# A change to a kernel

A Trainium2 kernel in Tile for eight cores. Each change is traced through the code before it is run; then its result is given, and at the end why.

## The inputs

From the reference program:

~~~python
kernel_name = 'mk_flamingo_gated_d1_seqx_r4_ee75bf'
~~~

The reference program's inputs, by name, type and shape, before any split over the cores:

~~~text
x: bfloat16 [4, 1024, 256]
ctx_1024: bfloat16 [4, 154, 256]
g_xattn: bfloat16 [1]
g_ffn: bfloat16 [1]
L0_xattn_wq: bfloat16 [16, 256, 16]
L0_xattn_bq: bfloat16 [16, 16]
L0_xattn_wk: bfloat16 [16, 256, 16]
L0_xattn_bk: bfloat16 [16, 16]
L0_xattn_wv: bfloat16 [16, 256, 16]
L0_xattn_bv: bfloat16 [16, 16]
L0_xattn_wo: bfloat16 [256, 256]
L0_xattn_bo: bfloat16 [256]
L0_ffn_router_w: bfloat16 [256, 16]
L0_ffn_expert_bias: bfloat16 [16]
L0_ffn_shared_w1: bfloat16 [1, 256, 1024]
L0_ffn_shared_w2: bfloat16 [1, 256, 1024]
L0_ffn_shared_w3: bfloat16 [1, 1024, 256]
L0_ffn_routed_w1: bfloat16 [16, 256, 256]
L0_ffn_routed_w2: bfloat16 [16, 256, 256]
L0_ffn_routed_w3: bfloat16 [16, 256, 256]
~~~

## The kernel

This version passes the check below.

~~~python
import concourse.bass as bass
import concourse.tile as tile
from concourse import mybir
from concourse.kernels.custom_comms.mesh import tile_mesh_allgather_device
BF = mybir.dt.bfloat16
F32 = mybir.dt.float32
F16 = mybir.dt.float16
U16 = mybir.dt.uint16
ALU = mybir.AluOpType
ACTF = mybir.ActivationFunctionType
AX = mybir.AxisListType
PSUM = bass.MemoryType.PSUM
NK = 154
GH = 4
GK = GH * NK
CS = 124
NCH = 5
def input_shard_spec():
    return {
        "x": (("core_a", "core_b"), "hbm", None),
        "ctx_1024": (("core_a", "core_b"), None, None),
    }
def kernel(tc, ins, outs):
    nc = tc.nc
    out = outs[0]
    with (
        tc.sbuf_pool(name="const", bufs=1) as cp,
        tc.sbuf_pool(name="act", bufs=1) as ap,
        tc.sbuf_pool(name="work", bufs=2) as wp,
    ):
        x_sb = cp.tile([128, 4, 256], BF, name="x_sb")
        nc.sync.dma_start(out=x_sb[:], in_=ins["x"][:, :, :].rearrange("b (t p) d -> p (b t) d", p=128))
        ctx_sb = cp.tile([77, 2, 256], BF, name="ctx_sb")
        nc.scalar.dma_start(out=ctx_sb[:], in_=ins["ctx_1024"][:, :, :].rearrange("b (t p) d -> p (b t) d", p=77))
        wqkv = cp.tile([128, 3, 2, 16, 16], BF, name="wqkv")
        for i, n in enumerate(["wq", "wk", "wv"]):
            for c in range(2):
                eng = [nc.sync, nc.scalar][c]
                eng.dma_start(out=wqkv[:, i, c], in_=ins["L0_xattn_" + n][:, c * 128:(c + 1) * 128, :].rearrange("h p d -> p h d"))
        bqv = cp.tile([128, 2, 2], BF, name="bqv")
        for i, n in enumerate(["bq", "bv"]):
            nc.gpsimd.dma_start(out=bqv[:, i], in_=ins["L0_xattn_" + n][:, :].flatten().rearrange("(c p) -> p c", p=128))
        gx = cp.tile([128, 2], BF, name="gx")
        nc.gpsimd.dma_start(out=gx[:, 0:1], in_=ins["g_xattn"][:].partition_broadcast(128))
        nc.gpsimd.dma_start(out=gx[:, 1:2], in_=ins["g_ffn"][:].partition_broadcast(128))
        bo_b = cp.tile([128, 256], BF, name="bo_b")
        nc.gpsimd.dma_start(out=bo_b[:], in_=ins["L0_xattn_bo"][:].partition_broadcast(128))
        eb_b = cp.tile([128, 16], BF, name="eb_b")
        nc.gpsimd.dma_start(out=eb_b[:], in_=ins["L0_ffn_expert_bias"][:].partition_broadcast(128))
        wo_sb = cp.tile([128, 2, 256], BF, name="wo_sb")
        nc.sync.dma_start(out=wo_sb[:], in_=ins["L0_xattn_wo"][:, :].rearrange("(c p) d -> p c d", p=128))
        rw_sb = cp.tile([128, 2, 16], BF, name="rw_sb")
        nc.sync.dma_start(out=rw_sb[:], in_=ins["L0_ffn_router_w"][:, :].rearrange("(c p) d -> p c d", p=128))
        sw1 = cp.tile([128, 2, 1024], BF, name="sw1")
        sw2 = cp.tile([128, 2, 1024], BF, name="sw2")
        sw3 = cp.tile([128, 8, 256], BF, name="sw3")
        nc.sync.dma_start(out=sw1[:], in_=ins["L0_ffn_shared_w1"][:, :, :].rearrange("n (c p) h -> p (n c) h", p=128))
        nc.sync.dma_start(out=sw2[:], in_=ins["L0_ffn_shared_w2"][:, :, :].rearrange("n (c p) h -> p (n c) h", p=128))
        nc.sync.dma_start(out=sw3[:], in_=ins["L0_ffn_shared_w3"][:, :, :].rearrange("n (c p) h -> p (n c) h", p=128))
        rw1 = cp.tile([128, 16, 2, 256], BF, name="rw1")
        rw2 = cp.tile([128, 16, 2, 256], BF, name="rw2")
        rw3 = cp.tile([128, 16, 2, 256], BF, name="rw3")
        for e0 in range(0, 16, 4):
            for t, n in ((rw1, "w1"), (rw2, "w2"), (rw3, "w3")):
                nc.sync.dma_start(out=t[:, e0:e0 + 4], in_=ins["L0_ffn_routed_" + n][e0:e0 + 4].rearrange("e (c p) h -> p e c h", p=128))
        ident = cp.tile([128, 128], BF, name="ident")
        nc.gpsimd.memset(ident[:], 0.0)
        nc.gpsimd.affine_select(out=ident[:], in_=ident[:], compare_op=ALU.not_equal, fill=1.0, base=0,
                                pattern=[[-1, 128]], channel_multiplier=1)
        identh = cp.tile([128, 128], F16, name="identh")
        nc.vector.tensor_copy(out=identh[:], in_=ident[:])
        mK = cp.tile([128, GH, NK], BF, name="mK")
        nc.gpsimd.memset(mK[:], 1.0)
        for hf in range(2):
            sl = mK[hf * 64:(hf + 1) * 64]
            nc.gpsimd.affine_select(out=sl, in_=sl, compare_op=ALU.is_ge, fill=0.0, base=0,
                                    pattern=[[-16, GH], [0, NK]], channel_multiplier=1)
            nc.gpsimd.affine_select(out=sl, in_=sl, compare_op=ALU.is_ge, fill=0.0, base=15,
                                    pattern=[[16, GH], [0, NK]], channel_multiplier=-1)
        mV = cp.tile([128, NCH, GH, 17], BF, name="mV")
        nc.gpsimd.memset(mV[:], 1.0)
        nc.gpsimd.affine_select(out=mV[:], in_=mV[:], compare_op=ALU.is_ge, fill=0.0, base=0,
                                pattern=[[CS, NCH], [-NK, GH], [0, 17]], channel_multiplier=1)
        nc.gpsimd.affine_select(out=mV[:], in_=mV[:], compare_op=ALU.is_ge, fill=0.0, base=NK - 1,
                                pattern=[[-CS, NCH], [NK, GH], [0, 17]], channel_multiplier=-1)
        tg = cp.tile([128, 2], F32, name="tg")
        nc.scalar.activation(tg[:], gx[:], ACTF.Tanh)
        xb = cp.tile([128, 4, 256], F32, name="xb")
        tbo = cp.tile([128, 256], F32, name="tbo")
        nc.gpsimd.tensor_scalar(out=tbo[:], in0=bo_b[:], scalar1=tg[:, 0:1], scalar2=None, op0=ALU.mult)
        for t in range(4):
            nc.gpsimd.tensor_tensor(out=xb[:, t], in0=x_sb[:, t], in1=tbo[:], op=ALU.add)
        mhalf = cp.tile([128, 1], F32, name="mhalf")
        nc.gpsimd.memset(mhalf[:], -0.5)
        def layernorm(src, dst, t):
            st = wp.tile([128, 6], F32, name="st")
            mv = wp.tile([128, 2], F32, name="mv")
            nc.vector.bn_stats(out=st[:], in_=src)
            nc.vector.bn_aggr(out=mv[:], in_=st[:])
            rs = wp.tile([128, 1], F32, name="rs")
            nc.vector.tensor_scalar(out=rs[:], in0=mv[:, 1:2], scalar1=1e-5, scalar2=None, op0=ALU.add)
            nc.gpsimd.tensor_tensor(out=rs[:], in0=rs[:], in1=mhalf[:], op=ALU.pow)
            nc.vector.tensor_scalar(out=dst, in0=src, scalar1=mv[:, 0:1], scalar2=rs[:], op0=ALU.subtract, op1=ALU.mult)
        x1 = ap.tile([128, 4, 256], F32, name="x1")
        with (
            tc.psum_pool(name="psA", bufs=2) as pA,
            tc.psum_pool(name="psS", bufs=2) as pS,
        ):
            cT = ap.tile([128, 2, 2, NK], F16, name="cT")
            cmean = ap.tile([128, 2], F32, name="cmean")
            cmb = ap.tile([128, 2], BF, name="cmb")
            for c in range(2):
                pt = pA.tile([128, 2, 78], BF, name="pa")
                for k in range(2):
                    nc.tensor.transpose(pt[:, k, 0:77], ctx_sb[:, k, c * 128:(c + 1) * 128], ident[:77, :77])
                sm = wp.tile([128, 1], F32, name="sm")
                nc.vector.tensor_reduce(out=sm[:], in_=pt[:, :, 0:77], axis=AX.XY, op=ALU.add)
                nc.vector.tensor_scalar(out=cmean[:, c:c + 1], in0=sm[:], scalar1=1.0 / NK, scalar2=None, op0=ALU.mult)
                nc.vector.tensor_scalar(out=cT[:, c].rearrange("p r (t k) -> p r t k", t=2), in0=pt[:, :, 0:77].unsqueeze(1).to_broadcast([128, 2, 2, 77]),
                                        scalar1=cmean[:, c:c + 1], scalar2=None, op0=ALU.subtract)
            nc.vector.tensor_copy(out=cmb[:], in_=cmean[:])
            wq = wqkv[:, 0].rearrange("p c h d -> p c (h d)")
            wk = wqkv[:, 1].rearrange("p c h d -> p c (h d)")
            wv = wqkv[:, 2].rearrange("p c h d -> p c (h d)")
            Kb = ap.tile([128, 2, GH, NK], F16, name="Kb")
            for m in range(2):
                pk = pA.tile([128, NK], F32, name="pa")
                for c in range(2):
                    nc.tensor.matmul(pk[:], lhsT=wk[:, c, m * 128:(m + 1) * 128], rhs=cT[:, c, 0], start=c == 0, stop=c == 1)
                nc.vector.tensor_tensor(out=Kb[:, m], in0=pk[:].unsqueeze(1).to_broadcast([128, GH, NK]), in1=mK[:], op=ALU.mult)
            Kf = Kb[:].rearrange("p m h k -> p m (h k)")
            vb = ap.tile([128, 2], F32, name="vb")
            pvb = pA.tile([128, 2], F32, name="pa")
            for m in range(2):
                for c in range(2):
                    nc.tensor.matmul(pvb[:, m:m + 1], lhsT=wv[:, c, m * 128:(m + 1) * 128], rhs=cmb[:, c:c + 1], start=c == 0, stop=c == 1)
            nc.vector.tensor_tensor(out=vb[:], in0=pvb[:], in1=bqv[:, 1], op=ALU.add)
            Vb = ap.tile([128, NCH, 4, GH, 17], BF, name="Vb")
            cTf = cT[:].rearrange("p c r k -> p c (r k)")
            for ch in range(NCH):
                rows = min(CS, GK - ch * CS)
                pv = pA.tile([128, 256], F32, name="pa")
                k0 = (ch * CS) % NK
                for c in range(2):
                    nc.tensor.matmul(pv[:rows], lhsT=cTf[:, c, k0:k0 + rows], rhs=wv[:, c], start=c == 0, stop=c == 1)
                nc.vector.tensor_tensor(
                    out=Vb[:rows, ch, :, :, 0:16], in0=pv[:rows].rearrange("p (g j d) -> p g j d", g=4, j=GH),
                    in1=mV[:rows, ch, :, 0:16].unsqueeze(1).to_broadcast([rows, 4, GH, 16]), op=ALU.mult)
                nc.gpsimd.tensor_copy(out=Vb[:, ch, :, :, 16:17], in_=mV[:, ch, :, 16:17].unsqueeze(1).to_broadcast([128, 4, GH, 1]))
            xnT = ap.tile([128, 2, 512], F16, name="xnT")
            for t in range(4):
                xn = wp.tile([128, 256], F16, name="xn")
                layernorm(x_sb[:, t], xn[:], t)
                pt = pA.tile([128, 2, 128], F16, name="pa")
                for c in range(2):
                    nc.tensor.transpose(pt[:, c], xn[:, c * 128:(c + 1) * 128], identh[:])
                nc.vector.tensor_copy(out=xnT[:, :, t * 128:(t + 1) * 128], in_=pt[:])
            qT = ap.tile([128, 2, 512], F16, name="qT")
            bqf = ap.tile([128, 2], F32, name="bqf")
            nc.vector.tensor_copy(out=bqf[:], in_=bqv[:, 0])
            for m in range(2):
                pq = pA.tile([128, 512], F32, name="pa")
                for c in range(2):
                    nc.tensor.matmul(pq[:], lhsT=wq[:, c, m * 128:(m + 1) * 128], rhs=xnT[:, c], start=c == 0, stop=c == 1)
                nc.scalar.activation(qT[:, m], pq[:], ACTF.Identity, bias=bqf[:, m:m + 1])
            for hf in range(2):
                q0 = hf * 256
                on = [wp.tile([128, 256], BF, name=f"on{i}") for i in range(2)]
                for g in range(4):
                    m, r0 = g // 2, (g % 2) * 64
                    ps = pS.tile([128, NCH, 256], F32, name="ps")
                    for ch in range(NCH):
                        rows = min(CS, GK - ch * CS)
                        nc.tensor.matmul(ps[:rows, ch], lhsT=Kf[r0:r0 + 64, m, ch * CS:ch * CS + rows],
                                         rhs=qT[r0:r0 + 64, m, q0:q0 + 256], start=True, stop=True)
                    pT = wp.tile([128, NCH, 256], BF, name="pT")
                    nc.scalar.activation(pT[:CS, :4], ps[:CS, :4], ACTF.Exp, scale=0.25)
                    nc.scalar.activation(pT[:120, 4], ps[:120, 4], ACTF.Exp, scale=0.25)
                    po = pA.tile([128, 2, GH, 17], F32, name="pa")
                    for t in range(2):
                        for ch in range(NCH):
                            rows = min(CS, GK - ch * CS)
                            nc.tensor.matmul(po[:, t].rearrange("p j d -> p (j d)"), lhsT=pT[:rows, ch, t * 128:(t + 1) * 128],
                                             rhs=Vb[:rows, ch, g].rearrange("p j d -> p (j d)"), start=ch == 0, stop=ch == NCH - 1)
                    rc = wp.tile([128, 2, GH, 1], F32, name="rc")
                    nc.vector.reciprocal(out=rc[:], in_=po[:, :, :, 16:17])
                    for t in range(2):
                        nc.vector.tensor_tensor(out=on[t][:, g * 64:(g + 1) * 64].rearrange("p (j d) -> p j d", j=GH),
                                                in0=po[:, t, :, 0:16], in1=rc[:, t].to_broadcast([128, GH, 16]), op=ALU.mult)
                for t in range(2):
                    tt = hf * 2 + t
                    pt = pA.tile([128, 2, 128], BF, name="pa")
                    cxT = wp.tile([128, 2, 128], BF, name="cxT")
                    for c in range(2):
                        nc.tensor.transpose(pt[:, c], on[t][:, c * 128:(c + 1) * 128], ident[:])
                        nc.vector.tensor_scalar(out=cxT[:, c], in0=pt[:, c], scalar1=vb[:, c:c + 1], scalar2=None, op0=ALU.add)
                    py = pA.tile([128, 256], F32, name="pa")
                    for c in range(2):
                        nc.tensor.matmul(py[:], lhsT=cxT[:, c], rhs=wo_sb[:, c], start=c == 0, stop=c == 1)
                    nc.vector.scalar_tensor_tensor(out=x1[:, tt], in0=py[:], scalar=tg[:, 0:1], in1=xb[:, tt], op0=ALU.mult, op1=ALU.add)
        xT = ap.tile([128, 2, 512], F16, name="xT")
        gates = ap.tile([128, 4, 16], F32, name="gates")
        with tc.psum_pool(name="psB", bufs=2) as pB:
            for t in range(4):
                xn = wp.tile([128, 256], F16, name="xn2")
                layernorm(x1[:, t], xn[:], t)
                pt = pB.tile([128, 2, 128], F16, name="pb")
                for c in range(2):
                    nc.tensor.transpose(pt[:, c], xn[:, c * 128:(c + 1) * 128], identh[:])
                nc.vector.tensor_copy(out=xT[:, :, t * 128:(t + 1) * 128], in_=pt[:])
                pl = pB.tile([128, 16], F32, name="pl")
                for c in range(2):
                    nc.tensor.matmul(pl[:], lhsT=xT[:, c, t * 128:(t + 1) * 128], rhs=rw_sb[:, c], start=c == 0, stop=c == 1)
                sc = wp.tile([128, 16], F32, name="sc")
                nc.scalar.activation(sc[:], pl[:], ACTF.Tanh, scale=0.5)
                nc.vector.tensor_scalar(out=sc[:], in0=sc[:], scalar1=0.5, scalar2=0.5, op0=ALU.mult, op1=ALU.add)
                sel = wp.tile([128, 16], F32, name="sel")
                nc.vector.tensor_tensor(out=sel[:], in0=sc[:], in1=eb_b[:], op=ALU.add)
                mx = wp.tile([128, 8], F32, name="mx")
                nc.vector.max(out=mx[:], in_=sel[:])
                nc.vector.scalar_tensor_tensor(out=gates[:, t], in0=sel[:], scalar=mx[:, 1:2], in1=sc[:], op0=ALU.is_ge, op1=ALU.mult)
        acc = ap.tile([128, 4, 256], F32, name="acc")
        with (
            tc.psum_pool(name="psH", bufs=2) as pH,
            tc.psum_pool(name="psY", bufs=2) as pY,
        ):
            def hidden(w1s, w2s, dst):
                pa = pH.tile([128, 512], F32, name="ha")
                pb = pH.tile([128, 512], F32, name="hb")
                for c in range(2):
                    nc.tensor.matmul(pa[:], lhsT=w1s[c], rhs=xT[:, c], start=c == 0, stop=c == 1)
                for c in range(2):
                    nc.tensor.matmul(pb[:], lhsT=w2s[c], rhs=xT[:, c], start=c == 0, stop=c == 1)
                s = wp.tile([128, 512], BF, name="s")
                nc.scalar.activation(s[:], pa[:], ACTF.Silu)
                nc.vector.tensor_tensor(out=dst, in0=pb[:], in1=s[:], op=ALU.mult)
            hs = ap.tile([128, 8, 512], BF, name="hs")
            for k in range(8):
                hidden([sw1[:, c, k * 128:(k + 1) * 128] for c in range(2)], [sw2[:, c, k * 128:(k + 1) * 128] for c in range(2)], hs[:, k])
            for t in range(4):
                py = pY.tile([128, 256], F32, name="py")
                for k in range(8):
                    nc.tensor.matmul(py[:], lhsT=hs[:, k, t * 128:(t + 1) * 128], rhs=sw3[:, k], start=k == 0, stop=k == 7)
                nc.vector.tensor_copy(out=acc[:, t], in_=py[:])
            for e in range(16):
                he = wp.tile([128, 2, 512], BF, name="he")
                for k in range(2):
                    hidden([rw1[:, e, c, k * 128:(k + 1) * 128] for c in range(2)], [rw2[:, e, c, k * 128:(k + 1) * 128] for c in range(2)], he[:, k])
                for t in range(4):
                    py = pY.tile([128, 256], F32, name="py")
                    for k in range(2):
                        nc.tensor.matmul(py[:], lhsT=he[:, k, t * 128:(t + 1) * 128], rhs=rw3[:, e, k], start=k == 0, stop=k == 1)
                    nc.vector.scalar_tensor_tensor(out=acc[:, t], in0=py[:], scalar=gates[:, t, e:e + 1], in1=acc[:, t], op0=ALU.mult, op1=ALU.add)
        fin = ap.tile([128, 4, 256], BF, name="fin")
        for t in range(4):
            nc.vector.scalar_tensor_tensor(out=fin[:, t], in0=acc[:, t], scalar=tg[:, 1:2], in1=x1[:, t], op0=ALU.mult, op1=ALU.add)
        every = ap.tile([128, 8, 1024], BF, name="every")
        tile_mesh_allgather_device(tc, every[:], fin[:].rearrange("p t d -> p (t d)"), "R p f -> S p R f", replica_groups=[list(range(8))])
        o2 = out[:, :, :].rearrange("b (r t p) d -> p (b r) t d", p=128, t=4)
        for r in range(8):
            [nc.sync, nc.scalar][r % 2].dma_start(out=o2[:, r], in_=every[:, r].rearrange("p (t d) -> p t d", t=4))
~~~

## The check

Each version is built for the chip and then run in the instruction-level simulator with its race detector on. The run must end, and the outputs must be finite and agree with the reference within bounds. A version can fail by a data race, a semaphore race, a deadlock, NaN or inf, wrong values, a read of memory that it has not written, or a refusal by the build. The simulator fills memory that was never written with NaN and refuses most reads of bytes that still belong to an earlier tile. Tile gives a tile its slot at its first write; tiles of one tag take their slots in the order in which the code first writes them, while other ready work may be reordered; a deadlock over slots is found when the kernel is built.

## Change 1, to the kernel above

~~~diff
--- before.py
+++ after.py
@@ -1,11 +1,14 @@
 import concourse.bass as bass
 import concourse.tile as tile
 from concourse import mybir
+from concourse.bass_types import dram_disjoint_views
 from concourse.kernels.custom_comms.mesh import tile_mesh_allgather_device
 BF = mybir.dt.bfloat16
 F32 = mybir.dt.float32
 F16 = mybir.dt.float16
 U16 = mybir.dt.uint16
+I16 = mybir.dt.int16
+I32 = mybir.dt.int32
 ALU = mybir.AluOpType
 ACTF = mybir.ActivationFunctionType
 AX = mybir.AxisListType
@@ -15,6 +18,8 @@
 GK = GH * NK
 CS = 124
 NCH = 5
+NT = 23
+XW = 264
 def input_shard_spec():
     return {
         "x": (("core_a", "core_b"), "hbm", None),
@@ -27,6 +32,7 @@
         tc.sbuf_pool(name="const", bufs=1) as cp,
         tc.sbuf_pool(name="act", bufs=1) as ap,
         tc.sbuf_pool(name="work", bufs=2) as wp,
+        tc.tile_pool(name="dram", bufs=1, space=bass.MemoryType.DRAM) as dp,
     ):
         x_sb = cp.tile([128, 4, 256], BF, name="x_sb")
         nc.sync.dma_start(out=x_sb[:], in_=ins["x"][:, :, :].rearrange("b (t p) d -> p (b t) d", p=128))
@@ -57,12 +63,13 @@
         nc.sync.dma_start(out=sw1[:], in_=ins["L0_ffn_shared_w1"][:, :, :].rearrange("n (c p) h -> p (n c) h", p=128))
         nc.sync.dma_start(out=sw2[:], in_=ins["L0_ffn_shared_w2"][:, :, :].rearrange("n (c p) h -> p (n c) h", p=128))
         nc.sync.dma_start(out=sw3[:], in_=ins["L0_ffn_shared_w3"][:, :, :].rearrange("n (c p) h -> p (n c) h", p=128))
-        rw1 = cp.tile([128, 16, 2, 256], BF, name="rw1")
-        rw2 = cp.tile([128, 16, 2, 256], BF, name="rw2")
-        rw3 = cp.tile([128, 16, 2, 256], BF, name="rw3")
+        w12 = cp.tile([128, 16, 2, 2, 256], BF, name="w12")
+        w3 = cp.tile([128, 16, 2, 256], BF, name="w3")
         for e0 in range(0, 16, 4):
-            for t, n in ((rw1, "w1"), (rw2, "w2"), (rw3, "w3")):
-                nc.sync.dma_start(out=t[:, e0:e0 + 4], in_=ins["L0_ffn_routed_" + n][e0:e0 + 4].rearrange("e (c p) h -> p e c h", p=128))
+            for j in range(2):
+                for e in range(e0, e0 + 4):
+                    nc.sync.dma_start(out=w12[:, e, :, j], in_=ins["L0_ffn_routed_w%d" % (j + 1)][e].rearrange("(c p) h -> p c h", p=128))
+            nc.sync.dma_start(out=w3[:, e0:e0 + 4], in_=ins["L0_ffn_routed_w3"][e0:e0 + 4].rearrange("e (c p) h -> p e c h", p=128))
         ident = cp.tile([128, 128], BF, name="ident")
         nc.gpsimd.memset(ident[:], 0.0)
         nc.gpsimd.affine_select(out=ident[:], in_=ident[:], compare_op=ALU.not_equal, fill=1.0, base=0,
@@ -104,7 +111,8 @@
         x1 = ap.tile([128, 4, 256], F32, name="x1")
         with (
             tc.psum_pool(name="psA", bufs=2) as pA,
-            tc.psum_pool(name="psS", bufs=2) as pS,
+            tc.psum_pool(name="psS", bufs=4) as pS,
+            tc.psum_pool(name="psO", bufs=1) as pO,
         ):
             cT = ap.tile([128, 2, 2, NK], F16, name="cT")
             cmean = ap.tile([128, 2], F32, name="cmean")
@@ -122,13 +130,14 @@
             wq = wqkv[:, 0].rearrange("p c h d -> p c (h d)")
             wk = wqkv[:, 1].rearrange("p c h d -> p c (h d)")
             wv = wqkv[:, 2].rearrange("p c h d -> p c (h d)")
-            Kb = ap.tile([128, 2, GH, NK], F16, name="Kb")
+            Kb = ap.tile([128, 2, CS * NCH], F16, name="Kb")
+            nc.gpsimd.memset(Kb[:, :, GK:], 0.0)
             for m in range(2):
                 pk = pA.tile([128, NK], F32, name="pa")
                 for c in range(2):
                     nc.tensor.matmul(pk[:], lhsT=wk[:, c, m * 128:(m + 1) * 128], rhs=cT[:, c, 0], start=c == 0, stop=c == 1)
-                nc.vector.tensor_tensor(out=Kb[:, m], in0=pk[:].unsqueeze(1).to_broadcast([128, GH, NK]), in1=mK[:], op=ALU.mult)
-            Kf = Kb[:].rearrange("p m h k -> p m (h k)")
+                nc.vector.tensor_tensor(out=Kb[:, m, 0:GK].rearrange("p (h k) -> p h k", h=GH), in0=pk[:].unsqueeze(1).to_broadcast([128, GH, NK]), in1=mK[:], op=ALU.mult)
+            Kf = Kb
             vb = ap.tile([128, 2], F32, name="vb")
             pvb = pA.tile([128, 2], F32, name="pa")
             for m in range(2):
@@ -138,7 +147,7 @@
             Vb = ap.tile([128, NCH, 4, GH, 17], BF, name="Vb")
             cTf = cT[:].rearrange("p c r k -> p c (r k)")
             for ch in range(NCH):
-                rows = min(CS, GK - ch * CS)
+                rows = CS
                 pv = pA.tile([128, 256], F32, name="pa")
                 k0 = (ch * CS) % NK
                 for c in range(2):
@@ -168,18 +177,20 @@
                 on = [wp.tile([128, 256], BF, name=f"on{i}") for i in range(2)]
                 for g in range(4):
                     m, r0 = g // 2, (g % 2) * 64
-                    ps = pS.tile([128, NCH, 256], F32, name="ps")
+                    pT = wp.tile([128, NCH, 256], BF, name="pT")
                     for ch in range(NCH):
-                        rows = min(CS, GK - ch * CS)
-                        nc.tensor.matmul(ps[:rows, ch], lhsT=Kf[r0:r0 + 64, m, ch * CS:ch * CS + rows],
+                        rows = CS
+                        if ch % 2 == 0:
+                            ps = pS.tile([128, 2, 256], F32, name="big")
+                        nc.tensor.matmul(ps[:rows, ch % 2], lhsT=Kf[r0:r0 + 64, m, ch * CS:ch * CS + rows],
                                          rhs=qT[r0:r0 + 64, m, q0:q0 + 256], start=True, stop=True)
-                    pT = wp.tile([128, NCH, 256], BF, name="pT")
-                    nc.scalar.activation(pT[:CS, :4], ps[:CS, :4], ACTF.Exp, scale=0.25)
-                    nc.scalar.activation(pT[:120, 4], ps[:120, 4], ACTF.Exp, scale=0.25)
+                        if ch % 2 == 1 or ch == NCH - 1:
+                            c0, n = ch - ch % 2, ch % 2 + 1
+                            nc.scalar.activation(pT[:CS, c0:c0 + n], ps[:CS, 0:n], ACTF.Exp, scale=0.25)
                     po = pA.tile([128, 2, GH, 17], F32, name="pa")
                     for t in range(2):
                         for ch in range(NCH):
-                            rows = min(CS, GK - ch * CS)
+                            rows = CS
                             nc.tensor.matmul(po[:, t].rearrange("p j d -> p (j d)"), lhsT=pT[:rows, ch, t * 128:(t + 1) * 128],
                                              rhs=Vb[:rows, ch, g].rearrange("p j d -> p (j d)"), start=ch == 0, stop=ch == NCH - 1)
                     rc = wp.tile([128, 2, GH, 1], F32, name="rc")
@@ -198,62 +209,154 @@
                     for c in range(2):
                         nc.tensor.matmul(py[:], lhsT=cxT[:, c], rhs=wo_sb[:, c], start=c == 0, stop=c == 1)
                     nc.vector.scalar_tensor_tensor(out=x1[:, tt], in0=py[:], scalar=tg[:, 0:1], in1=xb[:, tt], op0=ALU.mult, op1=ALU.add)
-        xT = ap.tile([128, 2, 512], F16, name="xT")
-        gates = ap.tile([128, 4, 16], F32, name="gates")
-        with tc.psum_pool(name="psB", bufs=2) as pB:
-            for t in range(4):
-                xn = wp.tile([128, 256], F16, name="xn2")
-                layernorm(x1[:, t], xn[:], t)
-                pt = pB.tile([128, 2, 128], F16, name="pb")
-                for c in range(2):
-                    nc.tensor.transpose(pt[:, c], xn[:, c * 128:(c + 1) * 128], identh[:])
+            xs_d = dp.tile([NT * 128, XW], F16, name="xs_d")
+            views = dram_disjoint_views(xs_d[:], 8)
+            zt = cp.tile([128, NT, XW], F16, name="zt")
+            nc.gpsimd.memset(zt[:], 0.0)
+            nc.sync.dma_start(out=xs_d[:].rearrange("(j p) w -> p j w", p=128), in_=zt[:])
+            xg = ap.tile([128, 4, 2, XW], F16, name="xg")
+            nc.gpsimd.memset(xg[:, :, :, 256:], 0.0)
+            meta = xg[:].bitcast(F32)
+            iot = cp.tile([128, 512], I16, name="iot")
+            nc.gpsimd.iota(iot[:], pattern=[[1, 512]], base=0, channel_multiplier=0)
+            ioe = cp.tile([128, 16], F32, name="ioe")
+            nc.vector.tensor_copy(out=ioe[:], in_=iot[:, 0:16])
+            ioj = cp.tile([1, NT], F32, name="ioj")
+            nc.vector.tensor_copy(out=ioj[:], in_=iot[0:1, 0:NT])
+            th4 = cp.tile([128, 4], F32, name="th4")
+            nc.vector.tensor_scalar(out=th4[:], in0=iot[:, 0:4], scalar1=128.0, scalar2=None, op0=ALU.mult)
+            tok = cp.tile([128, 4], I32, name="tok")
+            nc.gpsimd.iota(tok[:], pattern=[[128, 4]], base=0, channel_multiplier=1)
+            for k in range(2):
+                nc.vector.tensor_copy(out=meta[:, :, k, 129], in_=tok[:])
+            tri = cp.tile([128, 128], BF, name="tri")
+            nc.gpsimd.memset(tri[:], 1.0)
+            nc.gpsimd.affine_select(out=tri[:], in_=tri[:], compare_op=ALU.is_gt, fill=0.0, base=0,
+                                    pattern=[[1, 128]], channel_multiplier=-1)
+            ones = cp.tile([128, 128], BF, name="ones")
+            nc.gpsimd.memset(ones[:], 1.0)
+            xT = ap.tile([128, 2, 512], F16, name="xT")
+            pl = pA.tile([128, 4, 16], F32, name="pa")
+            for t in range(4):
+                layernorm(x1[:, t], xg[:, t, 0, 0:256], t)
+                nc.gpsimd.tensor_copy(out=xg[:, t, 1, 0:256], in_=xg[:, t, 0, 0:256])
+                pt = pS.tile([128, 2, 128], F16, name="big")
+                for c in range(2):
+                    nc.tensor.transpose(pt[:, c], xg[:, t, 0, c * 128:(c + 1) * 128], identh[:])
                 nc.vector.tensor_copy(out=xT[:, :, t * 128:(t + 1) * 128], in_=pt[:])
-                pl = pB.tile([128, 16], F32, name="pl")
-                for c in range(2):
-                    nc.tensor.matmul(pl[:], lhsT=xT[:, c, t * 128:(t + 1) * 128], rhs=rw_sb[:, c], start=c == 0, stop=c == 1)
-                sc = wp.tile([128, 16], F32, name="sc")
-                nc.scalar.activation(sc[:], pl[:], ACTF.Tanh, scale=0.5)
-                nc.vector.tensor_scalar(out=sc[:], in0=sc[:], scalar1=0.5, scalar2=0.5, op0=ALU.mult, op1=ALU.add)
-                sel = wp.tile([128, 16], F32, name="sel")
-                nc.vector.tensor_tensor(out=sel[:], in0=sc[:], in1=eb_b[:], op=ALU.add)
-                mx = wp.tile([128, 8], F32, name="mx")
-                nc.vector.max(out=mx[:], in_=sel[:])
-                nc.vector.scalar_tensor_tensor(out=gates[:, t], in0=sel[:], scalar=mx[:, 1:2], in1=sc[:], op0=ALU.is_ge, op1=ALU.mult)
-        acc = ap.tile([128, 4, 256], F32, name="acc")
-        with (
-            tc.psum_pool(name="psH", bufs=2) as pH,
-            tc.psum_pool(name="psY", bufs=2) as pY,
-        ):
-            def hidden(w1s, w2s, dst):
-                pa = pH.tile([128, 512], F32, name="ha")
-                pb = pH.tile([128, 512], F32, name="hb")
-                for c in range(2):
-                    nc.tensor.matmul(pa[:], lhsT=w1s[c], rhs=xT[:, c], start=c == 0, stop=c == 1)
-                for c in range(2):
-                    nc.tensor.matmul(pb[:], lhsT=w2s[c], rhs=xT[:, c], start=c == 0, stop=c == 1)
+                for c in range(2):
+                    nc.tensor.matmul(pl[:, t], lhsT=xT[:, c, t * 128:(t + 1) * 128], rhs=rw_sb[:, c], start=c == 0, stop=c == 1)
+            sc = ap.tile([128, 4, 16], F32, name="sc")
+            nc.scalar.activation(sc[:], pl[:], ACTF.Tanh, scale=0.5)
+            nc.vector.tensor_scalar(out=sc[:], in0=sc[:], scalar1=0.5, scalar2=0.5, op0=ALU.mult, op1=ALU.add)
+            sel = ap.tile([128, 4, 16], F32, name="sel")
+            nc.vector.tensor_tensor(out=sel[:], in0=sc[:], in1=eb_b[:].unsqueeze(1).to_broadcast([128, 4, 16]), op=ALU.add)
+            mx = ap.tile([128, 4, 8], F32, name="mx")
+            mi = ap.tile([128, 4, 8], U16, name="mi")
+            for t in range(4):
+                nc.vector.max(out=mx[:, t], in_=sel[:, t])
+                nc.vector.max_index(out=mi[:, t], in_max=mx[:, t], in_values=sel[:, t])
+            fi = ap.tile([128, 4, 2], F32, name="fi")
+            nc.vector.tensor_copy(out=fi[:], in_=mi[:, :, 0:2])
+            M = ap.tile([128, 4, 2, 16], BF, name="M")
+            nc.vector.tensor_tensor(out=M[:], in0=ioe[:].unsqueeze(1).unsqueeze(1).to_broadcast([128, 4, 2, 16]),
+                                    in1=fi[:].unsqueeze(3).to_broadcast([128, 4, 2, 16]), op=ALU.is_equal)
+            Ms = ap.tile([128, 4, 16], BF, name="Ms")
+            nc.vector.tensor_tensor(out=Ms[:], in0=M[:, :, 0], in1=M[:, :, 1], op=ALU.add)
+            pc = pA.tile([128, 5, 16], F32, name="pa")
+            nc.tensor.matmul(pc[:, 4], lhsT=ones[:], rhs=Ms[:, 0], start=True, stop=False)
+            for t in range(1, 4):
+                nc.tensor.matmul(pc[:, 4], lhsT=ones[:], rhs=Ms[:, t], start=False, stop=t == 3)
+            for t in range(4):
+                nc.tensor.matmul(pc[:, t], lhsT=tri[:], rhs=Ms[:, t], start=True, stop=t == 0)
+                for u in range(t):
+                    nc.tensor.matmul(pc[:, t], lhsT=ones[:], rhs=Ms[:, u], start=False, stop=u == t - 1)
+            cmp4 = ap.tile([128, 16, 4], F32, name="cmp4")
+            nc.vector.tensor_tensor(out=cmp4[:], in0=pc[:, 4].unsqueeze(2).to_broadcast([128, 16, 4]),
+                                    in1=th4[:].unsqueeze(1).to_broadcast([128, 16, 4]), op=ALU.is_gt)
+            ntl = ap.tile([128, 16], F32, name="ntl")
+            nc.vector.tensor_reduce(out=ntl[:], in_=cmp4[:], axis=AX.X, op=ALU.add)
+            incl = ap.tile([128, 16], F32, name="incl")
+            nc.vector.tensor_tensor_scan(out=incl[:], data0=ones[:, 0:16], data1=ntl[:], initial=0.0, op0=ALU.mult, op1=ALU.add)
+            excl = ap.tile([128, 16], F32, name="excl")
+            nc.vector.tensor_tensor(out=excl[:], in0=incl[:], in1=ntl[:], op=ALU.subtract)
+            spos = ap.tile([128, 4, 16], F32, name="spos")
+            nc.vector.scalar_tensor_tensor(out=spos[:], in0=excl[:].unsqueeze(1).to_broadcast([128, 4, 16]), scalar=128.0,
+                                           in1=pc[:, 0:4], op0=ALU.mult, op1=ALU.add)
+            tmp = ap.tile([128, 4, 2, 16], F32, name="tmp")
+            nc.vector.tensor_tensor(out=tmp[:], in0=M[:], in1=spos[:].unsqueeze(2).to_broadcast([128, 4, 2, 16]), op=ALU.mult)
+            slf = ap.tile([128, 4, 2], F32, name="slf")
+            nc.vector.tensor_reduce(out=slf[:], in_=tmp[:], axis=AX.X, op=ALU.add)
+            slot = ap.tile([128, 4, 2], I32, name="slot")
+            nc.vector.tensor_copy(out=slot[:], in_=slf[:])
+            nc.vector.tensor_tensor(out=tmp[:], in0=M[:], in1=sc[:].unsqueeze(2).to_broadcast([128, 4, 2, 16]), op=ALU.mult)
+            nc.vector.tensor_reduce(out=meta[:, :, :, 128], in_=tmp[:], axis=AX.X, op=ALU.add)
+            for t in range(4):
+                for k in range(2):
+                    nc.gpsimd.indirect_dma_start(
+                        out=views[t * 2 + k], out_offset=bass.IndirectOffsetOnAxis(ap=slot[:, t, k:k + 1], axis=0),
+                        in_=xg[:, t, k], in_offset=None)
+            cmpj = ap.tile([1, NT, 16], F32, name="cmpj")
+            nc.vector.tensor_tensor(out=cmpj[:], in0=ioj[:].unsqueeze(2).to_broadcast([1, NT, 16]),
+                                    in1=incl[0:1].unsqueeze(1).to_broadcast([1, NT, 16]), op=ALU.is_ge)
+            ej = ap.tile([1, NT], F32, name="ej")
+            nc.vector.tensor_reduce(out=ej[:], in_=cmpj[:], axis=AX.X, op=ALU.add)
+            eji = ap.tile([1, NT], I32, name="eji")
+            nc.vector.tensor_scalar(out=eji[:], in0=ej[:], scalar1=15.0, scalar2=None, op0=ALU.min)
+            acc = pO.tile([128, 4, 256], F32, name="acc")
+            hs = ap.tile([128, 8, 512], BF, name="hs")
+            for k in range(8):
+                pa = pS.tile([128, 512], F32, name="big")
+                pb = pS.tile([128, 512], F32, name="big")
+                for c in range(2):
+                    nc.tensor.matmul(pa[:], lhsT=sw1[:, c, k * 128:(k + 1) * 128], rhs=xT[:, c], start=c == 0, stop=c == 1)
+                for c in range(2):
+                    nc.tensor.matmul(pb[:], lhsT=sw2[:, c, k * 128:(k + 1) * 128], rhs=xT[:, c], start=c == 0, stop=c == 1)
                 s = wp.tile([128, 512], BF, name="s")
                 nc.scalar.activation(s[:], pa[:], ACTF.Silu)
-                nc.vector.tensor_tensor(out=dst, in0=pb[:], in1=s[:], op=ALU.mult)
-            hs = ap.tile([128, 8, 512], BF, name="hs")
-            for k in range(8):
-                hidden([sw1[:, c, k * 128:(k + 1) * 128] for c in range(2)], [sw2[:, c, k * 128:(k + 1) * 128] for c in range(2)], hs[:, k])
-            for t in range(4):
-                py = pY.tile([128, 256], F32, name="py")
+                nc.vector.tensor_tensor(out=hs[:, k], in0=pb[:], in1=s[:], op=ALU.mult)
+            for t in range(4):
                 for k in range(8):
-                    nc.tensor.matmul(py[:], lhsT=hs[:, k, t * 128:(t + 1) * 128], rhs=sw3[:, k], start=k == 0, stop=k == 7)
-                nc.vector.tensor_copy(out=acc[:, t], in_=py[:])
-            for e in range(16):
-                he = wp.tile([128, 2, 512], BF, name="he")
-                for k in range(2):
-                    hidden([rw1[:, e, c, k * 128:(k + 1) * 128] for c in range(2)], [rw2[:, e, c, k * 128:(k + 1) * 128] for c in range(2)], he[:, k])
+                    nc.tensor.matmul(acc[:, t], lhsT=hs[:, k, t * 128:(t + 1) * 128], rhs=sw3[:, k], start=(k == 0 and t % 2 == 0), stop=False)
+            xs = ap.tile([128, NT, XW], F16, name="xs")
+            xsm = xs[:].bitcast(F32)
+            xs_dr = xs_d[:].rearrange("(j p) w -> p j w", p=128)
+            for j0 in range(0, NT, 4):
+                j1 = min(NT, j0 + 4)
+                [nc.sync, nc.scalar][(j0 // 4) % 2].dma_start(out=xs[:, j0:j1], in_=xs_dr[:, j0:j1])
+            for j in range(NT):
+                e = nc.values_load(eji[0:1, j:j + 1], engines=[mybir.EngineType.PE], min_val=0, max_val=15,
+                                   skip_runtime_bounds_check_because="clamped to 0..15 above")
+                pt = pA.tile([128, 2, 128], F16, name="pa")
+                for c in range(2):
+                    nc.tensor.transpose(pt[:, c], xs[:, j, c * 128:(c + 1) * 128], identh[:])
+                xsT = wp.tile([128, 2, 128], F16, name="xsT")
+                nc.scalar.copy(xsT[:], pt[:])
+                pab = pS.tile([128, 2, 256], F32, name="big")
+                for c in range(2):
+                    nc.tensor.matmul(pab[:].rearrange("p a b -> p (a b)"), lhsT=xsT[:, c],
+                                     rhs=w12[:, bass.ds(e, 1), c].rearrange("p o a b -> p (o a b)"), start=c == 0, stop=c == 1)
+                s = wp.tile([128, 256], BF, name="sr")
+                nc.scalar.activation(s[:], pab[:, 0], ACTF.Silu)
+                h = wp.tile([128, 256], BF, name="h")
+                nc.vector.scalar_tensor_tensor(out=h[:], in0=s[:], scalar=xsm[:, j, 128:129], in1=pab[:, 1], op0=ALU.mult, op1=ALU.mult)
+                ph = pA.tile([128, 2, 128], BF, name="pa")
+                for c in range(2):
+                    nc.tensor.transpose(ph[:, c], h[:, c * 128:(c + 1) * 128], ident[:])
+                hT = wp.tile([128, 2, 128], BF, name="hT")
+                nc.vector.tensor_copy(out=hT[:], in_=ph[:])
+                py = pS.tile([128, 256], F32, name="big")
+                for c in range(2):
+                    nc.tensor.matmul(py[:], lhsT=hT[:, c], rhs=w3[:, bass.ds(e, 1), c].rearrange("p o b -> p (o b)"), start=c == 0, stop=c == 1)
+                y = wp.tile([128, 256], BF, name="y")
+                nc.scalar.copy(y[:], py[:])
+                G = wp.tile([128, 512], BF, name="G")
+                nc.vector.tensor_scalar(out=G[:], in0=iot[:], scalar1=xsm[:, j, 129:130], scalar2=None, op0=ALU.is_equal)
                 for t in range(4):
-                    py = pY.tile([128, 256], F32, name="py")
-                    for k in range(2):
-                        nc.tensor.matmul(py[:], lhsT=he[:, k, t * 128:(t + 1) * 128], rhs=rw3[:, e, k], start=k == 0, stop=k == 1)
-                    nc.vector.scalar_tensor_tensor(out=acc[:, t], in0=py[:], scalar=gates[:, t, e:e + 1], in1=acc[:, t], op0=ALU.mult, op1=ALU.add)
-        fin = ap.tile([128, 4, 256], BF, name="fin")
-        for t in range(4):
-            nc.vector.scalar_tensor_tensor(out=fin[:, t], in0=acc[:, t], scalar=tg[:, 1:2], in1=x1[:, t], op0=ALU.mult, op1=ALU.add)
+                    nc.tensor.matmul(acc[:, t], lhsT=G[:, t * 128:(t + 1) * 128], rhs=y[:], start=False, stop=(j == NT - 1 and t % 2 == 1))
+            fin = ap.tile([128, 4, 256], BF, name="fin")
+            for t in range(4):
+                nc.vector.scalar_tensor_tensor(out=fin[:, t], in0=acc[:, t], scalar=tg[:, 1:2], in1=x1[:, t], op0=ALU.mult, op1=ALU.add)
         every = ap.tile([128, 8, 1024], BF, name="every")
         tile_mesh_allgather_device(tc, every[:], fin[:].rearrange("p t d -> p (t d)"), "R p f -> S p R f", replica_groups=[list(range(8))])
         o2 = out[:, :, :].rearrange("b (r t p) d -> p (b r) t d", p=128, t=4)
~~~

### Trace

1. The hunks in order.
 - Imports and constants: `dram_disjoint_views`, `I16`, `I32`, `NT = 23`, `XW = 264`.
 - A DRAM pool `dp`.
 - Routed weights move to `w12` [128,16,2,2,256] and `w3`.
 - PSUM pools: `psS` goes to 4 buffers, `psO` with 1 buffer is added, and `psB`, `psH`, `psY` go.
 - `Kb` is padded to 620 columns, and `rows = CS` everywhere.
 - Scores use tag `big`, two chunks per tile.
 - The router becomes a batched top-2 with slot positions, a scatter into `xs_d`, a reload into `xs`, and 23 expert tiles with a register index `e`.
 - The output accumulates in PSUM tile `acc`.

2. PSUM space. `pa` tiles take at most 2 KiB, giving 2 banks. `big` is 2*256*4 = 2048 bytes times 4 buffers, giving 4 banks. `acc` is 4*256*4 = 4096 bytes, giving 2 banks. The sum is 8, exactly the banks the Trainium skill's PSUM page gives. It fits.

3. SBUF space. The large tiles are `w12` 32768, `w3` 16384, `zt` 12144, `xs` 12144, `every` 16384, `sw1..3` 12288 and `hs` 8192 bytes. With the rest the total is about 170 KiB, well under the usable 208.

4. Padding. GK = 616, and chunk 4 covers columns 496..619. Who writes 616..619? `nc.gpsimd.memset(Kb[:, :, GK:], 0.0)`, so those scores are 0 and their exp is 1. In `Vb`, row 120 of chunk 4 has index 616; for h=3, 616-462 = 154 > 153, so `mV` is 0 there, the denominator column included. For chunk 4, k0 = 496 % 154 = 34 and 34+124 = 158 ≤ 308, so the read of `cTf` stays inside. The extra rows add nothing.

5. Score tiles. ch=0 and ch=1 share one `big` tile, ch=2 and 3 the next, ch=4 a third. The exp at ch=1 covers c0=0, n=2; at ch=4 it covers c0=4, n=1. All five chunks of `pT[:124]` are written before `po` reads them. The second `start=True` in a bank clears bits, not data, and the first group is already complete.

6. Router logits. `pl[:, t]` holds four closed groups in one bank, each ended by c=1 before the next start. `pl` holds one `pa` slot throughout the loop; the transposes there use `big`. `pc` takes the other `pa` slot. No cycle over slots appears.

7. Positions. `tri` keeps i > p, so `lhsT=tri` counts earlier tokens of the same tile, and the `ones` matmuls add earlier tiles. `pc[:, 4]` is the expert count on every partition. In `pc`, t=0 has start and stop together; t=3 has start, then u=0,1,2 with stop at u=2. All counts are exact in F32.

8. Tile count. `ntl` counts thresholds 0, 128, 256, 384 below the count, which is ceil(count/128), and a count is at most 512. Is 23 enough? The sum of ceilings is at most (1024 + 16*127)/128 = 23.875, so 23. The largest slot is below 2944 = NT*128, so the scatter stays in bounds, and the slots are unique.

9. Expert index. `cmpj` counts experts whose inclusive end is ≤ j. For j past the total it gives 16, clamped to 15 by `ALU.min`. `incl[0:1]` is valid because the ones matmul fills every partition. `e` is therefore in 0..15 for `w12[:, bass.ds(e, 1), c]`, a moving operand of 512 columns, which is one bank of output.

10. Row contents. XW = 264 F16 is 132 F32 words; word 128 is the gate and word 129 the token. `xg[..., 0:256]` comes from `layernorm` for k=0 and the GpSimd copy for k=1; 256.. comes from the memset and then the two meta writes. Every byte sent is written. `xsm[:, j, 128:129]` starts at a multiple of 4 bytes, since 528*j + 512 is.

11. Can the F16 view of the gate matter? The low half of an F32 gate, read as F16, can have exponent 31, a NaN pattern. The lines moving it are `in_=xg[:, t, k]` and the `xs` load, both F16 to F16 without a cast, so bits go through. The F16 arithmetic readers take only `xs[:, j, c * 128:(c + 1) * 128]`, columns 0..255. No computed value becomes NaN; whether the simulator inspects the bytes of a plain DMA is not shown.

12. Unfilled slots. `zt` zeroes all of `xs_d` before the scatters. A padding row has x = 0, gate 0 and token 0; `h` is 0, so `y` is 0 and the match of `G` with token 0 adds 0. No NaN comes from unwritten DRAM.

13. DRAM order. Three accesses need it: the zero fill through `xs_d[:]`, eight scatters through `views[...]`, and loads through `xs_dr`. The DMA page says queues do not order dependent DMAs; a completion wait is needed. Tile generates these from overlapping accesses. The views are made from `xs_d[:]` and named as disjoint from each other, which the unique slots make true. How the function relates a view to its parent is left out. No printed line hides the parent relation.

14. `acc` bits. Columns t=0 and 1 are bank 0, t=2 and 3 bank 1. At k=0, t=0 `start` clears the bank. At t=1, k=0, start is False and the bits are clear, so it overwrites. Does a later start in the same bank wipe t=0? No: t=1 has none, and t=2 starts the other bank. Trip j=0 adds onto set bits, j=11 likewise; at j=22 stop falls on t=1 and t=3. This is the skill's idiom of one `first_mm` per bank for disjoint columns. PE writes land in issue order.

15. Expert loop. `pt` and `ph` alternate in `pa`, `pab` and `py` in `big`. Each of `xsT`, `hT`, `h`, `y`, `G` is written before its matmul or transpose. `scalar_tensor_tensor` has one PSUM input, `pab[:, 1]`, the other being `s` in SBUF. Transpose dtypes agree: F16 with `identh`, BF with `ident`. GpSimd touches no PSUM. `out` of `G` compares I16 tokens with exact F32 numbers.

16. Values. `mi[:, :, 0:2]` gives the same two experts as the old threshold at `mx[:, 1:2]`, barring ties. The gate is multiplied into `h`, and `h` and `y` round to BF, a fraction of a percent each. Reductions write F32, so low-precision accumulation is not evident.

17. Weighing. Space, bits, indices and padding all close. The riskiest access is the scatter through `views[t * 2 + k]` into zeroed `xs_d` and its reload; unique slots below 2944 and tracked overlap with `xs_d` close it as far as printed. The residual doubts are the view relation in step 13 and a finiteness check on the F16 bytes in step 11. The forecast is a pass.

Verdict before the run: it passes the check (chance of passing: 75 in 100).

### Result

The version produced NaN or inf.

~~~text
concourse.bass_interp.WorkerFailure: Worker process crashed during simulation: 1 (exit code 1), 2 (exit code 1), 3 (exit code 1), 4 (exit code 1), 5 (exit code 1), 6 (exit code 1), 7 (exit code 1), 8 (exit code 1)
Worker 1 raised bass_rust.NonfiniteError: xg_601 has 2 nan elements, 0.005918560606060606%
(The other workers' errors are in this exception's `raised`, and on stderr.)
~~~

## Trying a fix

Step 11 has it: low halves of F32 gates in `xg` are NaN patterns as F16. The message's 2 elements at 0.0059185606% give 33792 = 128 * 264, exactly one `xg[:, t, k]` scatter source. The `xs_d` reload repeats the slip; all these moves need integer views.

~~~diff
--- before.py
+++ after.py
@@ -210,9 +210,9 @@
                         nc.tensor.matmul(py[:], lhsT=cxT[:, c], rhs=wo_sb[:, c], start=c == 0, stop=c == 1)
                     nc.vector.scalar_tensor_tensor(out=x1[:, tt], in0=py[:], scalar=tg[:, 0:1], in1=xb[:, tt], op0=ALU.mult, op1=ALU.add)
-            xs_d = dp.tile([NT * 128, XW], F16, name="xs_d")
+            xs_d = dp.tile([NT * 128, XW], I16, name="xs_d")
             views = dram_disjoint_views(xs_d[:], 8)
             zt = cp.tile([128, NT, XW], F16, name="zt")
             nc.gpsimd.memset(zt[:], 0.0)
-            nc.sync.dma_start(out=xs_d[:].rearrange("(j p) w -> p j w", p=128), in_=zt[:])
+            nc.sync.dma_start(out=xs_d[:].rearrange("(j p) w -> p j w", p=128), in_=zt[:].bitcast(I16))
             xg = ap.tile([128, 4, 2, XW], F16, name="xg")
             nc.gpsimd.memset(xg[:, :, :, 256:], 0.0)
@@ -296,5 +296,5 @@
                     nc.gpsimd.indirect_dma_start(
                         out=views[t * 2 + k], out_offset=bass.IndirectOffsetOnAxis(ap=slot[:, t, k:k + 1], axis=0),
-                        in_=xg[:, t, k], in_offset=None)
+                        in_=xg[:].bitcast(I16)[:, t, k], in_offset=None)
             cmpj = ap.tile([1, NT, 16], F32, name="cmpj")
             nc.vector.tensor_tensor(out=cmpj[:], in0=ioj[:].unsqueeze(2).to_broadcast([1, NT, 16]),
@@ -324,5 +324,5 @@
             for j0 in range(0, NT, 4):
                 j1 = min(NT, j0 + 4)
-                [nc.sync, nc.scalar][(j0 // 4) % 2].dma_start(out=xs[:, j0:j1], in_=xs_dr[:, j0:j1])
+                [nc.sync, nc.scalar][(j0 // 4) % 2].dma_start(out=xs[:].bitcast(I16)[:, j0:j1], in_=xs_dr[:, j0:j1])
             for j in range(NT):
                 e = nc.values_load(eji[0:1, j:j + 1], engines=[mybir.EngineType.PE], min_val=0, max_val=15,
~~~

Every move of a packed row now has I16 on both sides, so no gate half is read as a float and no cast arises. Transposes read only F16 columns 0..255, and the gate and token are read as F32. Sizes, offsets and slots are unchanged. The remaining risk is a fault that this stop hid, most likely in the order between the scatters through `views` and the reload, or in the expert loop. A pass is likelier. Chance of passing: 76 in 100.

The patched version stopped with an error in the simulator.

~~~text
concourse.bass_interp.WorkerFailure: Worker process crashed during simulation: 1 (exit code 1), 2 (exit code 1), 3 (exit code 1), 4 (exit code 1), 5 (exit code 1), 6 (exit code 1), 7 (exit code 1), 8 (exit code 1)
Worker 1 raised AssertionError: dram_disjoint_views violated on 'xs_d_597': p1 write StridedArrayDescriptor(base=0, dims=[(528, 2944), (2, 264), (1, 2)]) overlaps p0 write (inst I-741)
(The other workers' errors are in this exception's `raised`, and on stderr.)
~~~

### A second try, on top of the first

The first try's fault is gone: `xg` is no longer reported, and a second fault that it hid now shows. The message, cut to worker 1, says that a write of p1 overlaps one of p0 on `xs_d`, the latter by instruction I-741. Its dims are bytes: 2944 = 23 * 128 rows of 528 = 264 * 2, from base 0, so the write counts as the whole of `xs_d`. The labels p0 and p1 likely name `views[0]` and `views[1]`. The change's `views = dram_disjoint_views(xs_d[:], 8)` promises disjoint writes; the rows in `slot` are unique only in value, and the footprint checked is all of `xs_d`. The repair must withdraw that promise for all eight scatters. Writing through `xs_d[:]` does so, and Tile then orders the fill, each scatter and the reloads.

~~~diff
--- before.py
+++ after.py
@@ -211,5 +211,4 @@
                     nc.vector.scalar_tensor_tensor(out=x1[:, tt], in0=py[:], scalar=tg[:, 0:1], in1=xb[:, tt], op0=ALU.mult, op1=ALU.add)
             xs_d = dp.tile([NT * 128, XW], I16, name="xs_d")
-            views = dram_disjoint_views(xs_d[:], 8)
             zt = cp.tile([128, NT, XW], F16, name="zt")
             nc.gpsimd.memset(zt[:], 0.0)
@@ -295,5 +294,5 @@
                 for k in range(2):
                     nc.gpsimd.indirect_dma_start(
-                        out=views[t * 2 + k], out_offset=bass.IndirectOffsetOnAxis(ap=slot[:, t, k:k + 1], axis=0),
+                        out=xs_d[:], out_offset=bass.IndirectOffsetOnAxis(ap=slot[:, t, k:k + 1], axis=0),
                         in_=xg[:].bitcast(I16)[:, t, k], in_offset=None)
             cmpj = ap.tile([1, NT, 16], F32, name="cmpj")
~~~

No disjointness is declared any more, so that assertion has nothing to test. Each scatter overlaps the one before it on `xs_d[:]` and waits for it; the order is a chain in program order, so no cycle arises. Rows, bytes and tile sizes stay as they were. What remains is a fault later in the path, in the reload, the register-indexed matmuls or the values, none of which has been shown to run. A pass is likelier. Chance of passing: 80 in 100.

The patched version passed the check.

The run confirms both repairs together; the patched version was not run on a chip. The I16 views only quiet the check, as the bytes moved are the same. "All these moves need integer views" is too strong: an F32 view of a packed row holds no NaN either. Writing through `xs_d[:]` orders more than the unique rows need and gives up any overlap among the eight scatters. The import of `dram_disjoint_views` stays unused.

## Why change 1 failed

The rule of the first fault: a DMA's source is tested for NaN in the dtype of its access, even where the DMA only moves bits. Before the change the gates lay in an F32 tile, `gates`, and no DMA carried them. Packing them under F16 columns made their low halves readable as F16. The high half of a gate in 0..1 and both halves of a token, at most 511, cannot have exponent 31.

The rule of the second: views declared disjoint are compared by the footprint recorded for each write, and the message gives the write of an indirect scatter all 2944 rows, whatever rows its indices name. Unique values in `slot` therefore cannot make eight such views disjoint. The kernel before the change had no DRAM scatter.

On a chip only the checker objects to the F16 type: source and destination dtypes match, so by the Trainium skill's DMA page there is no cast and the default operation is a memory copy.

The trace in hindsight. Step 11 found the bit pattern and both moves that carry it, then set them aside with "No computed value becomes NaN", which is true of computed values only. It left open whether the simulator inspects a DMA's bytes. It also never estimated how often the pattern occurs: 1024 gates per core at about 1 in 32 for arbitrary low bits give about 32 NaN patterns, so at least one is nearly certain, on every schedule.

Step 13 held a second slip: it took the views as disjoint from each other, "which the unique slots make true". The rows are distinct, but the second run refused that claim for the footprints that the check compares. Its doubt was aimed at the relation of a view to its parent, which no run settled: the first run stopped at `xg`, the second at the overlap, and the patched version has no views.

Step 17 closed the scatter on "unique slots below 2944" and forecast a pass. The 23.875 of step 8 and the 8 banks of step 2 recount correctly.

To carry over. When a DMA moves bits under a float dtype other than the one they were written in, as F32 metadata in an F16 tile, ask whether they can read as NaN in that dtype and how many words are drawn. This simulator can reject the raw bits even though no arithmetic uses them. When views are declared disjoint, ask what footprint the check records for each write: unique run-time indices do not narrow that of an indirect scatter.
